# A change to a kernel

A Trainium2 kernel in raw Bass. Each change is traced through the code before it is run; then its result is given, and at the end why.

## The inputs

From the reference program:

~~~python
kernel_name = 'mk_gnn_resnorm_d2_gnn_r8_2a0757'
~~~

The reference program's inputs, by name, type and shape:

~~~text
x: float32 [12500, 128]
src: int32 [200000]
dst: int32 [200000]
edge_attr_128: float32 [200000, 128]
L0_gnn_W_l: float32 [128, 128]
L0_gnn_W_r: float32 [128, 128]
L0_gnn_att: float32 [4, 32]
L0_gnn_bias: float32 [128]
L0_gnn_ln_gamma: float32 [128]
L0_gnn_ln_beta: float32 [128]
L1_gnn_W1: float32 [128, 128]
L1_gnn_b1: float32 [128]
L1_gnn_W2: float32 [128, 128]
L1_gnn_b2: float32 [128]
~~~

## The kernel

This version passes the check below. Parts that the changes do not touch are left out, as marked.

~~~python
from contextlib import ExitStack
import concourse.bass as bass
from concourse import mybir
F32 = mybir.dt.float32
I32 = mybir.dt.int32
ALU = mybir.AluOpType
ACT = mybir.ActivationFunctionType
AX = mybir.AxisListType
P = 128
D = 128
H = 4
C = D // H
T = 8
G = P * T
U = 4
UP = 10
R = 5
HC = C + 1
WC = H * HC + H
NA = 48
# ... lines 21 to 25 left out
EXTRA = 0
LAST = 2
REAL = 12500
SPAN = 2 * P
# ... lines 30 to 32 left out
class Group:
# ... lines 34 to 37 left out
    def times(self, a, b=0):
        return a * self.c + b if self.j is None else self.j * (self.u * a) + (a * self.c + b)
# ... lines 40 to 42 left out
    def at_least(self, n):
        return self.j is not None or self.c >= n
# ... lines 45 to 54 left out
def sweep(eng, groups, step, ends=None, layer=0, back=1):
# ... lines 56 to 67 left out
def walk(eng, tag, groups, step, back, extra=0, wants=()):
# ... lines 69 to 95 left out
def wait_alone(eng, waits, sem, value):
    eng.wait_ge(sem, value)
    eng.sem_inc(waits, 1)
class Chain:
    def __init__(self, eng, sem):
        self.eng, self.sem, self.base, self.n = eng, sem, 0, 0
    def at(self, base, n=0):
        self.base, self.n = base, n
    def mark(self, ins):
        self.n += 1
        ins.then_inc(self.sem, 1)
    def link(self, ins):
        self.mark(ins)
        self.eng.wait_ge(self.sem, self.base + self.n)
def build(nc, a, out, edges, groups, blocks):
    nodes, real = blocks * P, REAL
    pairs = blocks // 2
# ... lines 113 to 116 left out
    with ctx:
# ... lines 118 to 122 left out
        xr_table = nc.dram_tensor("xr_table", (nodes + P, D), F32, kind="Internal").ap()
        sums_table = nc.dram_tensor("sums_table", (nodes + P, WC), F32, kind="Internal").ap()
# ... lines 125 to 128 left out
        iota_i = sb("iota_i", [P, P], I32)
        node_row = sb("node_row", [P, P])
        ids_i = sb("ids_i", [P, blocks], I32)
        node_id = sb("node_id", [P, blocks])
# ... lines 133 to 135 left out
        att_col = sb("att_col", [P, 1])
        att_heads = sb("att_heads", [P, NA])
        first_row = sb("first_row", [1, P])
# ... lines 139 to 144 left out
        ends_i = sb("ends_i", [1, 2 * groups], I32)
        firsts = sb("firsts", [P, groups])
        first_f = sb("first_f", [1, groups])
        ones = sb("ones", [1, P])
        spans = sb("spans", [1, 2 * groups], I32)
        starts = sb("starts", [1, groups + EXTRA + 2], I32)
        spots = groups // U + LAST
        homes = sb("homes", [1, spots + 2], I32)
# ... lines 153 to 156 left out
        dst_near = [sb(f"dst_near{s}", [P, T + 2], I32) for s in range(U)]
        dst_row = [sb(f"dst_row{s}", [P, G + T], I32) for s in range(U)]
# ... lines 159 to 163 left out
        prod = sb("prod", [P, T, D])
        wmsg = [sb(f"wmsg{s}", [P, T, WC]) for s in range(2)]
        win = sb("win", [P, WC])
        dst_big, dst_rel = [sb(f"dst_big{s}", [P, T + 2]) for s in range(2)], sb("dst_rel", [P, T])
# ... lines 168 to 174 left out
        r_exp, first_node = sb("r_exp", [P, H]), sb("first_node", [P, U])
# ... lines 176 to 193 left out
        firsts_bank = pA[0][:, 0:groups]
# ... lines 195 to 197 left out
        def S(name):
            if name not in sems:
                sems[name] = nc.alloc_semaphore(name)
            return sems[name]
# ... lines 202 to 211 left out
        xr_rows = xr_table[0:nodes, :].rearrange("(q p b) d -> p q (b d)", b=2, p=P)
# ... lines 213 to 219 left out
        ring_x, ring_a = row_slots[0:2 * R], row_slots[2 * R:3 * R]
        ring_b = (slots(edge_of[0]) + slots(edge_of[1]))[0:R]
        ring_w = (slots(edge_of[0], DW) + slots(edge_of[1], DW))[0:R]
        ring_c = (slots(node_of[0]) + slots(node_of[1]))[0:R]
        ring_d = (slots(dst_row[0]) + slots(dst_row[1]))[0:R]
        ring_e = (slots(dst_row[2]) + slots(dst_row[3]))[0:R]
        def split(t):
            return t[:, :, :].rearrange("p (q b) k -> p q b k", b=2)
        xr_pair, e_self_pair, sums_pair = split(xr[:, 0:blocks, :]), split(e_self), split(sums)
        xr_of = xr[:, 0:blocks, :].rearrange("p (q b) d -> p q (b d)", b=2)
        def heads_of(t):
            return t.rearrange("p b (h c) -> p b h c", h=H)
        def two(t):
            return t[:, :].unsqueeze(1).to_broadcast([P, 2, D])
        with nc.Block() as block:
            @block.sync
            def _(sp):
                for t, n in ((w_lr[:, 0:D], "W_l"), (w_lr[:, DW:DW + D], "W_r")):
                    sp.dma_start(t, a[n]).then_inc(S("products_in"), 16)
                def load(q):
                    if q.at_least(2 * R):
                        sp.wait_ge(S("x_taken"), q.times(1, 1 - 2 * R))
                    s = q.c % (2 * R)
                    sp.dma_start(ring_x[s], x_pair[q.times(1)]).then_inc(S(f"x_in{s}"), 16)
                def store(q):
# ... lines 245 to 251 stand in the diff
                for g in range(AHEAD):
                    sp.dma_start(src_idx[g][:, :], bass.AP(a["src"].tensor, g * G, [[T, P], [1, T]]))\
                      .then_inc(S(f"src_in0{g}"), 16)
                node_loop(sp, pairs, [(load, 0), (store, 7)])
            @block.gpsimd
            def _(pool):
# ... lines 258 to 261 left out
                pool.iota(iota_i[:, :], pattern=[[1, P]], base=0, channel_multiplier=0).then_inc(S("iota_ready"), 1)
                pool.iota(ids_i[:, :], pattern=[[P, blocks]], base=0, channel_multiplier=1)\
                    .then_inc(S("iota_ready"), 1)
                def add_linear(q):
                    pool.wait_ge(S("self_summed"), q.times(1, 1))
                    e_of = e_self_pair[:, q.times(1)]
                    pool.tensor_tensor(e_of, e_of, ring_w[q.c % R][:, :, D:DW], ALU.add).then_inc(S("e_made"), 1)
                node_loop(pool, pairs, [(add_linear, 0)])
            @block.tensor
            def _(pe):
                pe.wait_ge(S("ident_ready"), 1)
                def across(q):
                    pe.wait_ge(S(f"x_in{q.c % (2 * R)}"), q.use(16, 16, 2 * R))
                    if q.at_least(2):
                        pe.wait_ge(S("xT_ready"), q.times(1, -1))
                    for b in range(2):
                        ins = pe.transpose((pT1, pT2)[q.c % 2][:, b * P:(b + 1) * P], ring_x[q.c % (2 * R)][:, b, :],
                                           ident[:, :])
                    ins.then_inc(S("x_taken"), 1)
                def product(q):
                    pe.wait_ge(S("xT_ready"), q.times(1, 1))
                    if not q.at_least(1):
                        pe.wait_ge(S("products_in"), 32)
                        pe.wait_ge(S("linear_ready"), 1)
                    if q.at_least(2):
                        pe.wait_ge(S("xr_ready"), q.times(1, -1))
                        pe.wait_ge(S("self_added"), q.times(1, -1))
                    for b in range(2):
# ... lines 290 to 298 stand in the diff
                act.dma_start(att_col[:, :], a["att"].rearrange("(p o) -> p o", o=1)).then_inc(S("att_in"), 16)
                act.preload_act_table_set("natural_log_exp_and_others")
                act.wait_ge(S("eps_made"), 1)
                act.activation(warm[:, :], eps[:, :], ACT.Copy).then_inc(S("act_ready"), 1)
                ends = a["dst"][1:1 + groups * G].rearrange("(o g e) -> o g e", o=1, e=G)
                end_of = ends_i[:, :].rearrange("o (g k) -> o g k", k=2)
# ... lines 305 to 312 stand in the diff
                    n = min(P, nodes - first)
                    act.dma_start(x1_table[first:first + n, :], win[0:n, 0:D]).then_inc(S("pad_out"), 16)
                def copy_xT(q):
                    act.wait_ge(S("x_taken"), q.times(1, 1))
                    pT = (pT1, pT2)[q.c % 2]
                    act.activation(ring_a[q.c % R], pT[:, 0:2 * P].rearrange("p (b n) -> p b n", b=2), ACT.Copy)\
                       .then_inc(S("xT_ready"), 1)
                def copy_out(q):
                    s = q.c % R
                    act.wait_ge(S("lr_ready"), q.times(1, 1))
                    if q.at_least(R):
                        act.wait_ge(S(f"xl_out{s}"), q.use(16, 0, R))
                        act.wait_ge(S("e_made"), q.times(1, 1 - R))
# ... lines 326 to 328 left out
                node_loop(act, pairs, [(copy_xT, 0), (copy_out, 1)])
                act.wait_ge(S("act_ready"), 1)
                act.wait_ge(S("pad_out"), 16 + 16 * -(-(nodes - real) // P))
            @block.vector
            def _(v):
                done = 0
                def link(ins):
                    nonlocal done
                    done += 1
                    ins.then_inc(S("node_chain"), 1)
                    v.wait_ge(S("node_chain"), done)
                v.memset(eps[:, :], EPS).then_inc(S("eps_made"), 1)
                v.memset(win[:, :], 0.0).then_inc(S("zeros_ready"), 1)
# ... lines 342 to 344 left out
                link(v.tensor_tensor(att_part, w_lr[:, 0:D], att[:, :], ALU.mult))
                link(v.tensor_reduce(w_lr[:, D:DW], att_part.rearrange("p (h c) -> p h c", h=H), AX.X, ALU.add))
                link(v.tensor_scalar(w_lr[:, D:DW], w_lr[:, D:DW], GAT_SLOPE, None, ALU.mult))
                v.sem_inc(S("linear_ready"), 1)
                link(v.tensor_scalar(att[:, :], att[:, :], 1.0 - GAT_SLOPE, None, ALU.mult))
                v.memset(one[:, :], 1.0)
                v.memset(zero[:, :], 0.0)
                v.memset(step_pen[:, :], -BIG)
# ... lines 353 to 401 stand in the diff
                    v.wait_ge(S("xr_ready"), n)
                    r = lr_bank[q.c % 2][:, :, DW:DW + D]
                    v.tensor_tensor(h_self, ring_w[q.c % R][:, :, 0:D], r, ALU.add).then_inc(S("self_added"), 1)
                    v.wait_ge(S("self_added"), n)
                    v.scalar_tensor_tensor(h_self, h_self, 0.0, two(att), ALU.max, ALU.mult).then_inc(S("self_weighed"), 1)
                def sum_self(q):
# ... lines 408 to 427 stand in the diff
            if "xl" in tables:
                for s in range(R):
                    eng.wait_ge(S(f"xl_out{s}"), 16 * (pairs // R))
# ... lines 431 to 439 left out
        def sums_of(k0, k1):
            return msets[:, k0:k1, at_sums:at_sums + 2 * WC].rearrange("p f (b k) -> p f b k", b=2)
# ... lines 442 to 446 left out
        def at_rows(table, eng, start, width):
            at = eng.snap(start, min_val=0, max_val=nodes - SPAN)
            return bass.AP(table.tensor, at * width, [[2 * width, P], [1, 2 * width]])
# ... lines 450 to 481 left out
        def load_sums(act, start, k, landed):
            act.dma_start(piece(k, at_sums, 2 * WC), at_rows(sums_table, act, start, WC)).then_inc(S(landed), 16)
# ... lines 484 to 530 left out
        def variances(v, k0, k1, tag, n):
# ... lines 532 to 539 left out
            v.tensor_scalar(st[:, :, :, 8], st[:, :, :, 7], EPS, None, ALU.add).then_inc(S(f"{tag}_var_eps"), 1)
# ... lines 541 to 543 left out
        def refine(v, k0, k1, tag, n):
# ... lines 545 to 547 left out
            v.tensor_tensor(square, guess, guess, ALU.mult).then_inc(S(f"{tag}_square"), 1)
            v.wait_ge(S(f"{tag}_square"), n)
            v.scalar_tensor_tensor(square, square, -0.5, st[:, :, :, 8], ALU.mult, ALU.mult).then_inc(S(f"{tag}_error"), 1)
            v.wait_ge(S(f"{tag}_error"), n)
            v.scalar_tensor_tensor(guess, square, 1.5, guess, ALU.add, ALU.mult).then_inc(S(f"{tag}_root"), 1)
# ... lines 553 to 556 left out
        def load_group(sp, g):
            s = g.c % U
            sp.wait_ge(S("dst_taken0"), g.times(1, 1))
            sp.dma_start(dst_near[s][:, :], bass.AP(a["dst"].tensor, g.times(G), [[T, P], [1, T + 2]]))\
              .then_inc(S(f"near_in0{s}"), 16)
            sp.dma_start(dst_row[s][:, 0:G + 2], bass.AP(a["dst"].tensor, g.times(G), [[0, P], [1, G + 2]]))\
              .then_inc(S(f"row_in0{s}"), 16)
        def load_sources(sp, g):
            s = g.c % U
            sp.wait_ge(S("src_taken0"), g.times(1, 2))
            sp.dma_start(src_idx[s][:, :], bass.AP(a["src"].tensor, g.times(G), [[T, P], [1, T]]))\
              .then_inc(S(f"src_in0{s}"), 16)
        with nc.Block() as block:
            @block.sync
            def _(sp):
                base, n, n_more, home = (sp.alloc_register(r) for r in ("sp_base", "sp_n", "sp_n_more", "sp_home"))
                sp.reg_mov(n_more, 0)
                def window(first):
                    rows_at = sp.snap(first, min_val=0, max_val=nodes - 1)
                    return bass.AP(xr_table.tensor, rows_at * D, [[D, P], [1, D]])
                def step(g, near):
                    if g.j is None and g.c >= groups:
                        return
                    if merge_phase(g) == 3:
                        m = merge_of(g)
                        sp.load([home], homes[0:1, bass.ds(m.times(1), 1)])
                        wait_alone(sp, sp_waits, S("e_out"), 16)
                        wait_alone(sp, sp_waits, S("m_residual"), m.times(1, 1))
                        load_rows(sp, home, 0, "m_rows_in")
                    s = g.c % U
# ... lines 587 to 592 stand in the diff
                    def further():
                        sp.reg_add(base, base, P)
                        sp.reg_add(n_more, n_more, 1)
                        wait_alone(sp, sp_waits, S("xr_more_used"), sp.snap(n_more, min_val=1, max_val=1 << 20))
                        sp.dma_start(xr_more[:, :], window(base)).then_inc(S("xr_more_in"), 16)
# ... lines 598 to 603 stand in the diff
                for k in range(LAST):
                    load_rows(sp, last_homes[k], 1 + k, "last_rows_in")
                for s in range(BACK):
                    sp.wait_ge(S(f"rows_free0{s}"), groups // U + 1)
                    sp.dma_start(src_idx[s][:, :], bass.AP(a["src"].tensor, s * G, [[T, P], [1, T]]))\
                      .then_inc(S(f"src_in1{s}"), 16)
            @block.gpsimd
            def _(pool):
                tables_stored(pool, ("xl",))
                with pool.Fori(0, groups // U) as j:
                    for s in range(U):
                        wait_alone(pool, pool_waits, S(f"src_in0{s}"), j * 16 + 16)
                        wait_alone(pool, pool_waits, S(f"rows_free0{s}"), j + 1)
                        for t in range(T):
                            pool.indirect_dma_start(rows[s][:, t, 0:DW], None, xl_table[:, :],
                                                    bass.IndirectOffsetOnAxis(ap=src_idx[s][:, t:t + 1], axis=0))\
                                .then_inc(S(f"gathered0{s}"), 16)
            @block.tensor
            def _(pe):
# ... lines 623 to 627 left out
                pe.sem_inc(S("xr_more_used"), 1)
                pe.sem_inc(S("node_more_used"), 1)
                pe.sem_inc(S("edge_more_used"), 1)
                pe.sem_inc(S("m_residual"), 1)
# ... lines 632 to 639 left out
                def targets(g, span):
# ... lines 641 to 645 left out
                    def further():
# ... lines 647 to 652 left out
                        pe.sem_inc(S("node_more_used"), 1)
# ... lines 654 to 671 left out
                def sum_up(g, span):
# ... lines 673 to 679 left out
                    def further():
# ... lines 681 to 684 left out
                        pe.sem_inc(S("summed"), 1)
# ... lines 686 to 689 left out
                    if not (g.j is None and g.c + 2 >= groups):
                        ins = turn_pens(g + 2)
                    ins.then_inc(S("summed"), 1)
                def pick_last(g):
                    wait_alone(pe, pe_waits, S("win_ready"), count(n_win))
                    pe.matmul(pick, last_node[:, g.c % U:g.c % U + 1], win[:, :], start=True, stop=True)\
# ... lines 696 to 706 left out
                def step(g, near):
                    more = not (g.j is None and g.c >= groups)
                    beyond = not (g.j is None and g.c + 1 >= groups)
                    if not g.at_least(1):
# ... lines 711 to 716 stand in the diff
                    if more:
                        pe.wait_ge(S("run_ready"), g.times(1, 1))
                        run_h = by_head(run)
# ... lines 720 to 730 left out
                    if g.at_least(1):
# ... lines 732 to 734 left out
                    if not g.at_least(1):
                        turn_pens(g + 1).then_inc(S("first_turned"), 1)
                    if g.at_least(1):
# ... lines 738 to 740 left out
                sweep(pe, groups, step, spans)
            @block.scalar
            def _(act):
                n, n_win, n_out, node = (act.alloc_register(r) for r in ("act_n", "act_n_win", "act_n_out", "act_node"))
                act.reg_mov(n_win, 0)
                act.reg_mov(n_out, 0)
# ... lines 747 to 753 stand in the diff
                    act.dma_start(t[:, :], a[of]).then_inc(S("late_in"), 16)
                act.dma_start(b1[:, :], a["b1"].rearrange("(p o) -> p o", o=1)).then_inc(S("late_in"), 16)
                act.dma_start(e_table.rearrange("(q p b) h -> p q (b h)", p=P, b=2),
                              e_self[:, :, :].rearrange("p (q b) h -> p q (b h)", b=2)).then_inc(S("e_out"), 16)
                def merge_load(m):
                    wait_alone(act, act_waits, S("win_out"), count(n_out) + 16)
                    load_sums(act, home, 0, "m_sums_in")
                def next_home(m):
                    act.load([home], homes[0:1, bass.ds(m.times(1, 1), 1)])
# ... lines 763 to 768 left out
                def merge_out(m, k, start):
                    act.wait_ge(S("m_b_offset"), m.times(1, 1))
                    act.wait_ge(S("x1_out"), m.times(16, 16))
# ... lines 772 to 780 stand in the diff
                        act.wait_ge(S("h_ready"), g.times(2, half + 1))
                        act.activation(relu_h[0][:, k:k + 4, :], h, ACT.Relu, scale=1.0 - GAT_SLOPE)\
                           .then_inc(S("relu_ready"), 1)
# ... lines 784 to 786 left out
                def keep(g, span, between):
                    def visit(k):
# ... lines 789 to 791 left out
                        act.wait_ge(S("win_out"), count(n_out))
                        act.activation(win[:, :], pA[k][:, 0:WC], ACT.Copy).then_inc(S("win_ready"), 1)
                        if k == 0 and not (g.j is None and g.c + 2 >= groups):
# ... lines 795 to 798 left out
                        at = act.snap(node, min_val=0, max_val=nodes - 1)
                        act.dma_start(bass.AP(sums_table.tensor, at * WC, [[WC, P], [1, WC]]), win[:, :])\
                           .then_inc(S("win_out"), 16)
# ... lines 802 to 814 left out
                def enlarge(g):
                    act.wait_ge(S(f"near_in0{g.c % U}"), g.use(16, 16))
                    act.activation(dst_big[g.c % 2][:, :], dst_near[g.c % U][:, :], ACT.Copy, scale=BIG).then_inc(S("big_made"), 1)
# ... lines 818 to 830 left out
                def step(g, near):
                    later = not (g.j is None and g.c + 2 >= groups)
                    if not g.at_least(1):
                        for first in (g, g + 1):
                            enlarge(first)
                            distance(first)
                            node_one_hot(first)
# ... lines 838 to 844 left out
                    if not (g.j is None and g.c + 1 >= groups):
# ... lines 846 to 848 left out
                    def exp_now():
                        if not (g.j is None and g.c >= groups):
# ... lines 851 to 857 left out
                    if g.at_least(1):
                        keep(g + -1, near(g + -1), exp_now)
                    else:
# ... lines 861 to 866 stand in the diff
                    if merge_phase(g) == 4:
                        merge_out(merge_of(g), 0, home)
                        next_home(merge_of(g))
                sweep(act, groups, step, spans)
                last_homes = act_last[:] = [act.alloc_register(f"act_home{k}") for k in range(LAST)]
                act.load(last_homes, homes[0:1, spots - LAST:spots])
                act.reg_add(n_out, n_out, 16)
                wait_alone(act, act_waits, S("win_out"), count(n_out))
# ... lines 875 to 877 left out
            def _(v):
# ... lines 879 to 883 left out
                for s in range(U):
                    v.sem_inc(S(f"rows_free0{s}"), 1)
                v.sem_inc(S("dst_taken0"), U)
                v.sem_inc(S("src_taken0"), U)
# ... lines 888 to 897 stand in the diff
                    first, ids = first_node[:, s:s + 1], dst_row[s][:, 1:1 + G].rearrange("n (p t) -> n p t", t=T)
                    def further():
# ... lines 900 to 902 left out
                        v.tensor_scalar(first, first, float(P), None, ALU.add).then_inc(S("more_chain"), 1)
                        v.wait_ge(S("more_chain"), count(n_hide))
                        v.tensor_scalar(in_tiles(node_more), ids, first, None, ALU.is_equal).then_inc(S("node_more_made"), 1)
# ... lines 906 to 908 left out
                    v.tensor_tensor(last_node[:, s:s + 1], first, dst_row[s][:, G:G + 1], ALU.is_equal)
                def prepare(g):
                    big = dst_big[g.c % 2]
                    v.wait_ge(S("big_made"), g.times(1, 1))
                    v.tensor_tensor(by_head(step_pen)[:, :, 1:T], big[:, 1:T].unsqueeze(1).to_broadcast([P, H, T - 1]),
                                    big[:, 2:T + 1].unsqueeze(1).to_broadcast([P, H, T - 1]), ALU.subtract)\
                     .then_inc(S("src_taken0"), 1)
                    v.tensor_scalar(pen_first[g.c % 2][:, :], big[:, 1:T + 1], big[:, 0:1], -1.0, ALU.subtract, ALU.mult)
                    v.tensor_scalar(pen_last[g.c % 2][:, :], big[:, 1:T + 1], big[:, T + 1:T + 2], None, ALU.subtract)
                    v.tensor_tensor(is_last[g.c % 2][:, :], big[:, 1:T + 1], big[:, 2:T + 2], ALU.not_equal)\
                     .then_inc(S("pens_made"), 1)
                def maxima(g):
# ... lines 921 to 923 left out
                    v.tensor_tensor(by_head(logit), by_head(products), linear, ALU.add).then_inc(S("logits_made"), 1)
# ... lines 925 to 927 left out
                    v.tensor_tensor_scan(run[:, ::-1], step_pen[:, :0:-1], fwd[:, ::-1], -BIG,
                                         ALU.add, ALU.max).then_inc(S("run_ready"), 1)
                def weigh(g):
# ... lines 931 to 933 left out
                    v.tensor_tensor(heads[:, :, :, 0:C], rows[s][:, :, 0:D].rearrange("p t (h c) -> p t h c", h=H),
                                    weights.rearrange("p h t -> p t h").unsqueeze(3).to_broadcast([P, T, H, C]), ALU.mult)\
                     .then_inc(S(f"rows_free0{s}"), 1)
                def carry(g):
                    if g.at_least(1):
# ... lines 939 to 941 left out
                        v.tensor_tensor(by(carried), by(pick), r_exp[0:1, :].unsqueeze(2).to_broadcast([1, H, HC]),
                                        ALU.mult).then_inc(S("carried_made"), 1)
                        v.wait_ge(S("carried_made"), g.times(1, 1))
                        v.tensor_tensor(first_message, first_message, carried[:, 0:H * HC], ALU.add)
                def across(g):
# ... lines 947 to 949 left out
                    v.tensor_tensor_scan(carry_f[:, 1:P + 1], row_pen[:, 0, :], pT1[0:H, 0:P], carry_f[:, 0:1],
                                         ALU.add, ALU.max)
                    v.tensor_tensor_scan(carry_b[:, P - 1::-1], row_pen[:, 1, ::-1], pT1[0:H, 2 * P - 1:P - 1:-1],
# ... lines 953 to 959 stand in the diff
                                                        near_row.unsqueeze(1).to_broadcast([P, T, P]), ALU.is_equal)
                    def further():
# ... lines 962 to 965 left out
                        v.tensor_scalar(dst_rel[:, :], dst_rel[:, :], -float(P), None, ALU.add)\
# ... lines 967 to 970 left out
                def shift(g):
                    w = wmsg[g.c % 2]
                    v.wait_ge(S("carry_back"), g.times(1, 1))
                    v.tensor_tensor(from_f[:, :, :], back[:, 0:H].unsqueeze(2).to_broadcast([P, H, T]),
                                    pen_first[g.c % 2][:, :].unsqueeze(1).to_broadcast([P, H, T]), ALU.add)
                    soft.link(v.tensor_tensor(from_b[:, :, :], back[:, H:2 * H].unsqueeze(2).to_broadcast([P, H, T]),
                                              pen_last[g.c % 2][:, :].unsqueeze(1).to_broadcast([P, H, T]), ALU.add))
                    soft.link(v.tensor_tensor(top[:, :, :], from_f[:, :, :], by_head(run), ALU.max))
                    soft.link(v.tensor_tensor(top[:, :, :], top[:, :, :], from_b[:, :, :], ALU.max))
                    v.tensor_tensor(w[:, :, H * HC:WC], top[:, :, :].rearrange("p h t -> p t h"),
                                    is_last[g.c % 2][:, :].unsqueeze(2).to_broadcast([P, T, H]), ALU.mult)
                    v.tensor_tensor(shifted[:, :, T], from_f[:, :, 0], top[:, :, 0], ALU.subtract)
                    v.tensor_tensor(shifted[:, :, 0:T], by_head(logit), top[:, :, :], ALU.subtract)\
# ... lines 984 to 1010 left out
                def clear_neighbours(m):
                    n = (blocks + 1) * P - m.c * clear if m.j is None else clear
                    v.tensor_copy(neigh_t[:, bass.ds(m.times(clear), min(n, clear))], zero[:, :].to_broadcast([P, min(n, clear)]))
                def step(g, near):
# ... lines 1015 to 1022 stand in the diff
                        maxima(g)
                    if not (g.j is None and g.c + 1 >= groups):
                        further_one_hots(g + 1, near(g + 1))
                    if g.at_least(1):
# ... lines 1027 to 1029 left out
                    if not (g.j is None and g.c + 2 >= groups):
                        first_of(g + 2)
                    if g.at_least(1):
                        edge_one_hot(last, near(last))
                    if not (g.j is None and g.c + 1 >= groups):
# ... lines 1035 to 1070 left out
        with nc.Block() as block:
# ... lines 1072 to 1080 left out
            def _(act):
# ... lines 1082 to 1087 left out
                for f in range(LAST):
                    wait_alone(act, act_waits, S("last_made"), 1 + f)
                    wait_alone(act, act_waits, S("x1_out"), 16 * (spots - LAST + 1 + f))
                    act.dma_start(at_rows(x1_table, act, act_last[f], D), piece(1 + f, at_out)).then_inc(S("x1_out"), 16)
                wait_alone(act, act_waits, S("x1_out"), 16 * spots + 16)
                n64 = act.alloc_register("act_n64")
                act.reg_mov(n64, 64)
                def rest_scales(start, n, n16):
# ... lines 1096 to 1099 left out
                    act.sem_inc(S("rest_ready"), 1)
# ... lines 1101 to 1113 left out
            def _(v):
# ... lines 1115 to 1149 left out
                def rest_steps(start, n, n16):
                    links = [0]
                    def link(ins):
                        links[0] += 1
                        ins.then_inc(S(f"rest_link{links[0]}"), 1)
                        wait_alone(v, v_waits, S(f"rest_link{links[0]}"), n())
                    wait_alone(v, v_waits, S("rest_ready"), n())
                    link(weights_in(v, 0, 1, link))
                    v.sem_inc(S("rest_exp_in"), 1)
# ... lines 1159 to 1188 left out
        with nc.Block() as block:
            @block.sync
            def _(sp):
                sp.dma_start(dst_all, bass.AP(a["dst"].tensor, 1, [[T, P], [G, groups], [1, T]])).then_inc(S("dsts_in"), 16)
# ... lines 1193 to 1195 left out
                def load(g, parts=P):
                    s = g.c % U
                    sp.wait_ge(S("neigh_summed"), g.times(1, 1))
                    if g.at_least(BACK):
                        sp.dma_start(src_idx[s][:, :], bass.AP(a["src"].tensor, g.times(G), [[T, P], [1, T]]))\
                          .then_inc(S(f"src_in1{s}"), 16)
                    src = bass.AP(a["edge_attr"].tensor, g.times(G * D), [[T * D, parts], [1, T * D]])
                    sp.dma_start(attr[s][0:parts].rearrange("p t d -> p (t d)"), src).then_inc(S(f"attr_in{s}"), 16)
# ... lines 1204 to 1226 left out
            def _(pe):
                n, n_sum = pe.alloc_register("pe1_n"), pe.alloc_register("pe1_n_sum")
                pe.reg_mov(n_sum, 0)
                pe.sem_inc(S("neigh_summed"), U)
# ... lines 1231 to 1236 left out
                pe.sem_inc(S("x1_used"), U)
                pe.sem_inc(S("z_made"), 2)
# ... lines 1239 to 1283 left out
            def _(act):
                act.sem_inc(S("normed"), 1)
                act.sem_inc(S("rows_out"), 32)
# ... lines 1287 to 1317 left out
                act.sem_inc(S("left_done"), 1)
                def finish_left(start, n, n16):
# ... lines 1320 to 1329 left out
                    act.sem_inc(S("left_done"), 1)
                left_over(act, "act1l", finish_left, left, P)
            @block.vector
            def _(v):
# ... lines 1334 to 1336 left out
                v.sem_inc(S("added"), U)
                v.sem_inc(S("hT_made"), 1)
                v.sem_inc(S("act_made"), 1)
# ... lines 1340 to 1354 left out
                def mark_further(g, span):
                    def further():
                        v.reg_add(n_sum, n_sum, 1)
                        v.reg_add(at, at, P)
                        v.tensor_scalar(rel_more, rel_more, -float(P), None, ALU.add).then_inc(S("rel_more"), 1)
# ... lines 1360 to 1362 left out
                        v.tensor_tensor(nodes_from(at), nodes_from(at), more_bank, ALU.add).then_inc(S("more_added"), 1)
# ... lines 1364 to 1368 left out
                def add(g, span):
# ... lines 1370 to 1373 left out
                def hidden(of, start, ready):
                    v.scalar_tensor_tensor(of, across_bank, 2.0, nodes_from(start), ALU.mult, ALU.add).then_inc(S(ready), 1)
                def leaky_of(of, ready):
                    v.scalar_tensor_tensor(of, of, MLP_SLOPE, z_bank, ALU.mult, ALU.max).then_inc(S(ready), 1)
# ... lines 1378 to 1428 left out
def kernel(**inputs):
# ... lines 1430 to 1433 left out
    src, dst = np.asarray(inputs["src"]), np.asarray(inputs["dst"])
    n, edges = x.shape[0], src.shape[0]
    blocks = -(-(n + 1) // (2 * UP * P)) * 2 * UP
    groups = -(-edges // (U * G)) * U
# ... lines 1438 to 1457 left out
~~~

## The check

Each version is built for the chip and then run in the instruction-level simulator with its race detector on. The run must end, and the outputs must be finite and agree with the reference within bounds. A version can fail by a data race, a semaphore race, a deadlock, NaN or inf, wrong values, a read of memory that it has not written, or a refusal by the build. The simulator fills memory that was never written with NaN and refuses most reads of bytes that still belong to an earlier tile. The race detector takes semaphore waits and drains, with what follows from them, as order. Queue order serves between TensorE's matmuls and transposes, except in the row-tile case below; on another engine it does not order a compute instruction's write after an earlier compute instruction's read, whatever the distance. It also counts as data races, when nothing orders them, two engines on one PSUM bank and 32-partition quadrant, reads included; two matmuls from different row tiles of one tiling mode into one bank and quadrant; and two Pool instructions in which different Q7 cores both read or both write the same 16 partitions, the cores being counted from each operand's start partition. A wait on an engine's compute instruction covers its earlier compute instructions. Most reads of SBUF or PSUM bytes last written under another tensor's name are refused, padding included.

## Change 1, to the kernel above

~~~diff
--- before.py
+++ after.py
@@ -245,7 +245,7 @@
                     s = q.c % R
                     sp.wait_ge(S("xl_ready"), q.times(1, 1))
                     sp.dma_start(xl_pair[q.times(1)], ring_w[s]).then_inc(S(f"xl_out{s}"), 16)
-                    if s == R - 1:
+                    if s == R - 1 and q.c % UP < R:
                         sp.wait_ge(S("xr_ready"), q.times(1, 1))
                         sp.dma_start(xr_rows[:, bass.ds(q.times(1, 1 - R), R), :], xr_of[:, bass.ds(q.times(1, 1 - R), R), :])\
                           .then_inc(S("xr_out"), 16)
@@ -290,9 +290,10 @@
                         ins = pe.matmul(lr_bank[q.c % 2][:, b, 0:DW + D], ring_a[q.c % R][:, b, :], w_lr[:, :],
                                         start=True, stop=True)
                     ins.then_inc(S("lr_ready"), 1)
+                    if q.j is None and q.c == 2:
+                        pe.wait_ge(S("first_ready"), 1)
+                        pe.matmul(firsts_bank, ones[:, :], first_f[:, :], start=True, stop=True).then_inc(S("first_spread"), 1)
                 node_loop(pe, pairs, [(across, 0), (product, 1)])
-                pe.wait_ge(S("first_ready"), 1)
-                pe.matmul(firsts_bank, ones[:, :], first_f[:, :], start=True, stop=True).then_inc(S("first_spread"), 1)
             @block.scalar
             def _(act):
                 act.dma_start(att[:, :], a["att"].partition_broadcast(P)).then_inc(S("att_in"), 16)
@@ -305,8 +306,6 @@
                 with nc.allow_non_contiguous_dma(reason="one number of each group"):
                     act.dma_start(end_of[:, :, 0:1], ends[:, :, 0:1]).then_inc(S("ends_in"), 16)
                     act.dma_start(end_of[:, 0:groups - 1, 1:2], ends[:, 0:groups - 1, G - 1:G]).then_inc(S("ends_in"), 16)
-                    act.dma_start(end_of[:, groups - 1:groups, 1:2],
-                                  a["dst"][edges:edges + 1].rearrange("(o g e) -> o g e", o=1, e=1)).then_inc(S("ends_in"), 16)
                 act.wait_ge(S("zeros_ready"), 1)
                 act.dma_start(xr_table[nodes:nodes + P, :], win[:, 0:D]).then_inc(S("pad_out"), 16)
                 for first in range(real, nodes, P):
@@ -353,49 +352,21 @@
                 v.memset(carried[:, :], 0.0)
                 v.memset(carry_f[:, :], -BIG)
                 v.memset(carry_b[:, :], -BIG)
-                def numbers_of_nodes():
-                    v.wait_ge(S("iota_ready"), 2)
-                    v.tensor_copy(node_row[:, :], iota_i[:, :])
-                    link(v.tensor_copy(node_id[:, :], ids_i[:, :]))
-                    link(v.tensor_scalar(first_row[:, :], node_row[0:1, :], 0.0, None, ALU.is_equal))
-                def spans_of_groups():
-                    v.wait_ge(S("ends_in"), 48)
-                    pair_of = [t[:, :].rearrange("o (g k) -> o g k", k=2) for t in (ends_i, spans)]
-                    link(v.tensor_copy(spans[:, :], ends_i[:, :]))
-                    v.memset(ones[:, :], 1.0)
-                    v.tensor_copy(first_f[:, :], pair_of[0][:, :, 0]).then_inc(S("first_ready"), 1)
-                    link(v.tensor_tensor(pair_of[1][:, :, 1], pair_of[0][:, :, 1], pair_of[0][:, :, 0], ALU.subtract))
-                    link(v.tensor_scalar(pair_of[1][:, :, 1], pair_of[1][:, :, 1], 7, None, ALU.arith_shift_right))
-                def starts_of_steps():
-                    passed, limits, step_on = (prod[:, :, :].rearrange("p t d -> p (t d)")[0:1, k:k + groups + EXTRA] for k in (0, 256, 512))
-                    v.memset(limits, -float(real))
-                    v.memset(step_on, -float(P))
-                    link(v.memset(starts[:, 0:1], 0))
-                    link(v.tensor_scalar(limits[:, 0:groups - 1], first_f[:, 1:groups], -1.0, None, ALU.mult))
-                    link(v.tensor_tensor_scan(passed, step_on, limits, 0.0, ALU.add, ALU.max))
-                    v.tensor_scalar(starts[:, 1:groups + EXTRA], passed[:, 0:groups + EXTRA - 1], -float(nodes - P), -1.0,
-                                    ALU.max, ALU.mult)
-                    rest = starts[:, groups + EXTRA + 1:groups + EXTRA + 2]
-                    link(v.tensor_scalar(rest, passed[:, groups + EXTRA - 1:groups + EXTRA], float(real + P - 1), None, ALU.add))
-                    link(v.tensor_scalar(rest, rest, 7, None, ALU.arith_shift_right))
-                    link(v.tensor_scalar(starts[:, groups + EXTRA:groups + EXTRA + 1], passed[:, groups + EXTRA - 1:groups + EXTRA],
-                                         -1.0, None, ALU.mult))
-                def homes_of_merges():
-                    passed, limits, step_on = (prod[:, :, :].rearrange("p t d -> p (t d)")[0:1, k:k + spots] for k in (768, 832, 896))
-                    v.memset(limits, -float(real))
-                    v.memset(step_on, -float(SPAN))
-                    link(v.memset(homes[:, 0:1], 0))
-                    link(v.tensor_scalar(limits[:, 0:groups // U], first_f[:, 0:groups:U], -1.0, None, ALU.mult))
-                    link(v.tensor_tensor_scan(passed, step_on, limits, 0.0, ALU.add, ALU.max))
-                    v.tensor_scalar(homes[:, 1:spots], passed[:, 0:spots - 1], -float(nodes - SPAN), -1.0, ALU.max, ALU.mult)
-                    rest = homes[:, spots + 1:spots + 2]
-                    link(v.tensor_scalar(rest, passed[:, spots - 1:spots], float(real + SPAN - 1), None, ALU.add))
-                    link(v.tensor_scalar(rest, rest, 8, None, ALU.arith_shift_right))
-                    link(v.tensor_scalar(homes[:, spots:spots + 1], passed[:, spots - 1:spots], -1.0, None, ALU.mult))
-                def columns_of_heads():
-                    link(v.memset(att_heads[:, :], 0.0))
-                    for h in range(H):
-                        link(v.tensor_copy(att_heads[C * h:C * (h + 1), h:h + 1], att_col[C * h:C * (h + 1), :]))
+                v.wait_ge(S("iota_ready"), 2)
+                v.tensor_copy(node_row[:, :], iota_i[:, :])
+                link(v.tensor_copy(node_id[:, :], ids_i[:, :]))
+                link(v.tensor_scalar(first_row[:, :], node_row[0:1, :], 0.0, None, ALU.is_equal))
+                v.wait_ge(S("ends_in"), 32)
+                pair_of = [t[:, :].rearrange("o (g k) -> o g k", k=2) for t in (ends_i, spans)]
+                v.memset(ends_i[:, 0:1], 0)
+                v.memset(ends_i[:, 2 * groups - 1:2 * groups], real - 1)
+                link(v.scalar_tensor_tensor(pair_of[0][:, 1:groups, 0], pair_of[0][:, 0:groups - 1, 1], 1.0, pair_of[0][:, 1:groups, 0],
+                                            ALU.add, ALU.min))
+                link(v.tensor_copy(spans[:, :], ends_i[:, :]))
+                v.memset(ones[:, :], 1.0)
+                v.tensor_copy(first_f[:, :], pair_of[0][:, :, 0]).then_inc(S("first_ready"), 1)
+                link(v.tensor_tensor(pair_of[1][:, :, 1], pair_of[0][:, :, 1], pair_of[0][:, :, 0], ALU.subtract))
+                link(v.tensor_scalar(pair_of[1][:, :, 1], pair_of[1][:, :, 1], 7, None, ALU.arith_shift_right))
                 def hidden_self(q):
                     n = q.times(1, 1)
                     h_self = ring_d[q.c % R]
@@ -408,20 +379,11 @@
                     v.wait_ge(S("self_weighed"), q.times(1, 1))
                     v.tensor_reduce(e_self_pair[:, q.times(1)], heads_of(ring_d[q.c % R]), AX.X, ALU.add)\
                      .then_inc(S("self_summed"), 1)
-                    if q.j is None and q.c == 0:
-                        numbers_of_nodes()
-                    if q.j is None and q.c == 2:
-                        spans_of_groups()
                     if q.j is None and q.c == 4:
-                        starts_of_steps()
-                    if q.j is None and q.c == 6:
-                        homes_of_merges()
-                    if q.j is None and q.c == 7:
-                        columns_of_heads()
+                        v.wait_ge(S("first_spread"), 1)
+                        v.tensor_copy(firsts[:, :], firsts_bank)
                 node_loop(v, pairs, [(hidden_self, 0), (sum_self, 1)])
                 v.wait_ge(S("e_made"), pairs)
-                v.wait_ge(S("first_spread"), 1)
-                v.tensor_copy(firsts[:, :], firsts_bank)
         def tables_stored(eng, tables):
             if "xr" in tables:
                 eng.wait_ge(S("xr_out"), 16 * (pairs // R))
@@ -587,6 +549,8 @@
                     load_group(sp, g)
                     span = near(g)
                     if not g.at_least(1):
+                        for q in range(R, pairs, UP):
+                            sp.dma_start(xr_rows[:, q:q + R, :], xr_of[:, q:q + R, :]).then_inc(S("xr_out"), 16)
                         tables_stored(sp, ("xr", "xl"))
                     sp.dma_start(xr_win[s][:, :], window(span[0])).then_inc(S(f"xr_in{s}"), 16)
                     sp.reg_mov(base, span[0])
@@ -598,6 +562,8 @@
                     further_windows(sp, n, span, further)
                     if not (g.j is None and g.c + AHEAD >= groups):
                         load_sources(sp, g + AHEAD)
+                    if not g.at_least(1):
+                        sp.wait_ge(S("homes_made"), 1)
                 sweep(sp, groups, step, spans)
                 last_homes = [sp.alloc_register(f"sp_home{k}") for k in range(LAST)]
                 sp.load(last_homes, homes[0:1, spots - LAST:spots])
@@ -711,6 +677,7 @@
                         turn_pens(g).then_inc(S("first_turned"), 1)
                         sources(g)
                         targets(g, near(g))
+                        pe.wait_ge(S("heads_made"), 1)
                         attend(g)
                     if beyond:
                         sources(g + 1)
@@ -747,7 +714,6 @@
                 count = lambda r: act.snap(r, min_val=1, max_val=1 << 20)
                 home = act.alloc_register("act_home")
                 act.sem_inc(S("x1_out"), 16)
-                act.load([home], homes[0:1, 0:1])
                 for t, of in ((bias, "bias"), (gamma, "gamma"), (beta, "beta"), (b2, "b2")):
                     act.dma_start(t[:, :], a[of].partition_broadcast(P)).then_inc(S("late_in"), 16)
                 for t, of in ((w1, "W1"), (w2, "W2")):
@@ -772,9 +738,13 @@
                     scaled(act, k, piece(k, at_out), out_of_bank[k]).then_inc(S("m_b_normed"), 1)
                     wait_alone(act, act_waits, S("m_b_normed"), m.times(1, 1))
                     act.dma_start(at_rows(x1_table, act, start, D), piece(k, at_out)).then_inc(S("x1_out"), 16)
-                zeros = bass.AP(sums_table.tensor, 0, [[WC, P], [P * WC, blocks + 1], [1, WC]])
-                act.dma_start(zeros, win[:, :].unsqueeze(1).to_broadcast([P, blocks + 1, WC]))\
-                   .then_inc(S("win_out"), 16)
+                pads = [(0, SPAN // P, P)] + [(real, (nodes + P - real) // P, P)]
+                pads.append((nodes + P - (nodes + P - real) % P, 1, (nodes + P - real) % P))
+                for first, deep, parts in pads:
+                    act.dma_start(bass.AP(sums_table.tensor, first * WC, [[deep * WC, parts], [WC, deep], [1, WC]]),
+                                  win[0:parts, :].unsqueeze(1).to_broadcast([parts, deep, WC])).then_inc(S("sums_padded"), 16)
+                act.wait_ge(S("sums_padded"), 16 * len(pads))
+                act.sem_inc(S("win_out"), 16)
                 def relu(g):
                     for half, k in enumerate(range(0, T, 4)):
                         h = ph[0][:, k:k + 4, :]
@@ -861,6 +831,8 @@
                         exp_now()
                         act.wait_ge(S("first_turned"), 2)
                         take_pens()
+                        act.wait_ge(S("homes_made"), 1)
+                        act.load([home], homes[0:1, 0:1])
                     if later:
                         node_one_hot(g + 2)
                         enlarge(g + 2)
@@ -888,10 +860,43 @@
                 soft = Chain(v, S("soft_chain"))
                 v.tensor_copy(near_row, node_row[:, :]).then_inc(S("near_row_made"), 1)
                 v.wait_ge(S("near_row_made"), 1)
+                head = Chain(v, S("head_chain"))
+                link = head.link
+                def heads_and_homes():
+                    link(v.memset(att_heads[:, :], 0.0))
+                    for h in range(H):
+                        link(v.tensor_copy(att_heads[C * h:C * (h + 1), h:h + 1], att_col[C * h:C * (h + 1), :]))
+                    v.sem_inc(S("heads_made"), 1)
+                    passed, limits, step_on = (prod[:, :, :].rearrange("p t d -> p (t d)")[0:1, k:k + spots] for k in (768, 832, 896))
+                    v.memset(limits, -float(real))
+                    link(v.memset(step_on, -float(SPAN)))
+                    link(v.tensor_scalar(limits[:, 0:groups // U], first_f[:, 0:groups:U], -1.0, None, ALU.mult))
+                    link(v.tensor_tensor_scan(passed, step_on, limits, 0.0, ALU.add, ALU.max))
+                    link(v.tensor_scalar(limits, passed, float(SPAN), 0.0, ALU.add, ALU.min))
+                    v.tensor_scalar(homes[:, 0:spots], limits, -1.0, None, ALU.mult)
+                    rest = homes[:, spots + 1:spots + 2]
+                    link(v.tensor_scalar(rest, passed[:, spots - 1:spots], float(real + SPAN - 1), None, ALU.add))
+                    link(v.tensor_scalar(rest, rest, 8, None, ALU.arith_shift_right))
+                    link(v.tensor_scalar(homes[:, spots:spots + 1], passed[:, spots - 1:spots], -1.0, None, ALU.mult))
+                    v.sem_inc(S("homes_made"), 1)
+                def starts_of_steps():
+                    passed, limits, step_on = (prod[:, :, :].rearrange("p t d -> p (t d)")[0:1, k:k + groups + EXTRA] for k in (0, 256, 512))
+                    v.memset(limits, -float(real))
+                    v.memset(step_on, -float(P))
+                    link(v.memset(starts[:, 0:1], 0))
+                    link(v.tensor_scalar(limits[:, 0:groups - 1], first_f[:, 1:groups], -1.0, None, ALU.mult))
+                    link(v.tensor_tensor_scan(passed, step_on, limits, 0.0, ALU.add, ALU.max))
+                    v.tensor_scalar(starts[:, 1:groups + EXTRA], passed[:, 0:groups + EXTRA - 1], -float(nodes - P), -1.0,
+                                    ALU.max, ALU.mult)
+                    rest = starts[:, groups + EXTRA + 1:groups + EXTRA + 2]
+                    link(v.tensor_scalar(rest, passed[:, groups + EXTRA - 1:groups + EXTRA], float(real + P - 1), None, ALU.add))
+                    link(v.tensor_scalar(rest, rest, 7, None, ALU.arith_shift_right))
+                    link(v.tensor_scalar(starts[:, groups + EXTRA:groups + EXTRA + 1], passed[:, groups + EXTRA - 1:groups + EXTRA],
+                                         -1.0, None, ALU.mult))
                 def first_of(g):
                     s = g.c % U
                     v.wait_ge(S(f"row_in0{s}"), g.use(16, 16))
-                    v.tensor_tensor(first_node[:, s:s + 1], node_id[:, 0:1], dst_row[s][:, 1:2], ALU.add)\
+                    v.tensor_tensor(first_node[:, s:s + 1], node_id[:, 0:1], firsts[:, bass.ds(g.times(1), 1)], ALU.add)\
                      .then_inc(S("first_made"), 1)
                 def further_one_hots(g, span):
                     s = g.c % U
@@ -953,7 +958,7 @@
                                          -BIG, ALU.add, ALU.max).then_inc(S("carry_ready"), 1)
                 def edge_one_hot(g, span):
                     s = g.c % U
-                    v.tensor_tensor(dst_rel[:, :], dst_near[s][:, 1:T + 1], dst_row[s][:, 1:2].to_broadcast([P, T]),
+                    v.tensor_tensor(dst_rel[:, :], dst_near[s][:, 1:T + 1], firsts[:, bass.ds(g.times(1), 1)].to_broadcast([P, T]),
                                     ALU.subtract).then_inc(S("dst_taken0"), 1)
                     wait_alone(v, v_waits, S("dst_taken0"), g.times(1, U + 1))
                     one_hot = lambda k: v.tensor_tensor(edge_of[k][:, :, :], dst_rel[:, :].unsqueeze(2).to_broadcast([P, T, P]),
@@ -1015,8 +1020,10 @@
                     last = g + -1
                     more = not (g.j is None and g.c >= groups)
                     if not g.at_least(1):
+                        heads_and_homes()
                         prepare(g)
                         first_of(g)
+                        starts_of_steps()
                         first_of(g + 1)
                         further_one_hots(g, near(g))
                     if more:
~~~

### Trace

1. Hunks in order.
 - sync store: `xr_out` stores restricted to `q.c % UP < R`.
 - tensor: the `firsts_bank` matmul moves into `product` at `q.c == 2`.
 - scalar: third `ends_in` DMA removed.
 - vector, first block: helpers inlined or removed; `ends_i` memsets plus a min; `ends_in` wait 32; `firsts` copied at `q.c == 4`.
 - sync, second block: deferred `xr_rows` stores; wait `homes_made`.
 - tensor: wait `heads_made`.
 - scalar: `home` load moved; zero fill of `sums_table` reduced to `pads` on new `sums_padded`; wait `homes_made`.
 - vector, second block: `head_chain`, `heads_and_homes`, `starts_of_steps`; `first_of` and `edge_one_hot` read `firsts`.

2. Sizes. real = 12500, so blocks = ceil(12501/2560)*20 = 100, nodes = 12800, pairs = 50. Stores in the first block happen at q = 4, 14, 24, 34, 44 (c % 10 = 4), covering 0-4, 10-14, and so on to 40-44. `range(R, pairs, UP)` gives 5, 15, 25, 35, 45, covering 5-9 to 45-49. That is ten stores, 160 on `xr_out`; `tables_stored` waits for 16 * (50 // 5) = 160. The count closes.

3. Does something overwrite `xr` while the deferred stores read it? In the kernel before the change no printed line of the first block waits on `xr_out`; the wait is already this one in `tables_stored` at step 0 of sync. The new DMAs sit directly before it, and the first `xr_win` load comes after it. `neigh_t` may share those bytes, but its declaration and the call of `clear_neighbours` are left out. What can be said is that the second block opens with stores possibly in flight in both versions, and everything derived from `xr_in` follows all ten.

4. `firsts_bank`. Tensor at product(2) waits `first_ready`. Vector raises it before its node loop, after `iota_ready` 2 and `ends_in` 32. Scalar issues both end DMAs before `zeros_ready`, and `linear_ready` is raised earlier in the vector program, so there is no cycle. Vector waits `first_spread` in sum_self(4), which needs only tensor's product(2). `ones` is memset before the copy that carries `first_ready`, and that wait covers earlier vector instructions. Does a node-loop write land in `pA[0]`? The loop writes `pT1`, `pT2` and `lr_bank`; the definitions are left out. `lr_bank` needs 2*(132+128) = 520 words, so presumably two banks each; with pT1 and pT2 that is six of eight, leaving room for pA. It cannot be settled further from the printed lines.

5. `ends_i`. The memsets touch index 0 and index 2*groups-1. The min reads k=1 of groups 0..groups-2 (up to index 2*groups-3) and k=0 of groups 1.., and writes k=0. There is no overlap with the unlinked memsets. The link then covers all three before the copy into `spans`. The last index, no longer loaded by DMA, is written by the memset. All readers are later. Writing after the DMAs is ordered by the wait for 32.

6. Meaning of the min: first_g = min(end_{g-1}+1, dst_first). If both groups share node 500, first = 500. If group g-1 ends at 500 and the next starts at 503, first = 501. Every edge still has dst >= first, and each group's windows run to its end through the span. Windows therefore cover 0..12499 without a hole, the last by `real - 1`. `spans` (the window bases) and `firsts` (the one-hots) come from the same numbers, so bases agree. Node 500 is not overwritten by a window starting at 501.

7. `pads`: (0, 2, 128) covers rows 0-255. (12500, 428//128 = 3, 128) covers 12500-12883. 428 % 128 = 44, so the last starts at 12928-44 = 12884 and covers 12884-12927. Three DMAs give 48; the wait is 16*3 = 48, then `sem_inc(win_out, 16)` supplies what the old DMA supplied. Window stores follow that wait, and `win` is overwritten only after it.

8. Could a merge read an unwritten row now that the middle is not zeroed? Let p_k = -passed_k = min(p_{k-1}+256, first of group 4k), p_0 = 0. New homes[k] = max(p_k - 256, 0). Rows [p_k-256, p_k) lie below the first node of group 4k. Earlier windows wrote them, provided the merge waits on the stores as `merge_load` does with `win_out`. If p_1 = 90, home is 0 and rows 90-255 are window data or pads. The next home is at most p_k because p_{k+1} <= p_k+256, so no row is skipped. homes[spots] = p_last, where the leftover starts. The largest home is 12500-256 = 12244, inside nodes - SPAN = 12544. The unwritten-read suspicion closes on this shift and on the first pad.

9. The merge read against later window writes: old homes[k] = p_{k-1} reached into rows still being stored, so new ranges lie lower; for k=0 both are 0. No new overlap appears.

10. `heads_and_homes`. The `step_on` memset is linked and covers `limits`. The scan follows a link, and the rewrite of `limits` follows the scan's link. The unlinked `homes[:, 0:spots]` write is covered by later links before `sem_inc(homes_made)`. Slices of `prod` are 768, 832, 896 plus about 51 each, disjoint from 0, 256, 512 plus groups used by `starts_of_steps`. `att_heads` copies are each linked, then `heads_made` lets tensor into `attend`. `att_col` arrives on `att_in`; that wait is among left-out lines, and the old `columns_of_heads` had none of its own.

11. Another engine using `prod` early? `relu_h` is written by scalar and its declaration is left out. Scalar's step 0 first goes through `for first in (g, g + 1)` with `distance` and `node_one_hot`, which need `first_node` of group 1. Vector makes that in `first_of(g + 1)`, after `starts_of_steps`, so its increment would cover the scratch work.

12. Waiting cycles: tensor waits `heads_made`, scalar and sync wait `homes_made`. Vector raises both before any wait on another engine's step work, since `near_row_made` is its own. No cycle forms. Scalar loads `home` at step 0, before the first merge. Sync reads `homes` only after its wait. `starts` has no printed reader in the second block.

13. `firsts[:, bass.ds(g.times(1), 1)]` is F32 beside I32 inputs, start partition 0, one column; numbers below 2^24 are exact. The guards `g.c + 2 >= groups` keep the index inside. `firsts` was written in the first block after `first_spread`. The later `dst_row` reload is still released by `dst_taken0` from `edge_one_hot`.

14. No fault follows from the printed lines. The riskiest new access is the merge's read of `sums_table` rows that are no longer zeroed. It is closed by `limits = min(passed + SPAN, 0)` with contiguous windows from the min on `ends_i`. What remains is unseen aliasing of `pA`, `prod` and `xr`. The forecast is a pass.

Verdict before the run: it passes the check (chance of passing: 80 in 100).

### Result

The version passed the check. It also gave the right result on a Trainium2 chip.

## Why change 1 passed

A near version deadlocked:

~~~text
DeadlockException: Deadlock detected!
simulate(): machine quiescent with 12 timeline(s) still parked — deadlock:
  Core 0: SP waits for DVE, DVE waits for SP.
  The program has branches, so an instruction said to be still to come may never run.
  Core 0: SP is stuck at I-1205 (RegisterMove, just before kernel.py:60): homes_made (Sem153) is 0 and must be >= 1. DVE I-3545 (EventSemaphore, just before kernel.py:881) would add 1, but comes 16 instructions after I-3518, where DVE is stuck.
[cut]
~~~

From that version to this one (the hunks that bear on the fault; 2 others are left out):

~~~diff
--- before.py
+++ after.py
@@ -859,7 +861,7 @@
                 v.tensor_copy(near_row, node_row[:, :]).then_inc(S("near_row_made"), 1)
                 v.wait_ge(S("near_row_made"), 1)
-                def constants_of_layers():
-                    head = Chain(v, S("head_chain"))
-                    link = head.link
+                head = Chain(v, S("head_chain"))
+                link = head.link
+                def heads_and_homes():
                     link(v.memset(att_heads[:, :], 0.0))
                     for h in range(H):
@@ -878,4 +880,5 @@
                     link(v.tensor_scalar(homes[:, spots:spots + 1], passed[:, spots - 1:spots], -1.0, None, ALU.mult))
                     v.sem_inc(S("homes_made"), 1)
+                def starts_of_steps():
                     passed, limits, step_on = (prod[:, :, :].rearrange("p t d -> p (t d)")[0:1, k:k + groups + EXTRA] for k in (0, 256, 512))
                     v.memset(limits, -float(real))
@@ -1018,8 +1021,9 @@
                     more = not (g.j is None and g.c >= groups)
                     if not g.at_least(1):
+                        heads_and_homes()
                         prepare(g)
                         first_of(g)
+                        starts_of_steps()
                         first_of(g + 1)
-                        constants_of_layers()
                         further_one_hots(g, near(g))
                     if more:
~~~

The easiest place to break is the new wait at the end of sync's step 0, `sp.wait_ge(S("homes_made"), 1)`. Sync loads group 1's `dst_row` only in step 1, through `load_group`. Vector's `first_of(g + 1)` waits for that load on `row_in01`. So `homes_made` must be raised before `first_of(g + 1)`. The line that keeps it right is `heads_and_homes()`, placed ahead of `prepare(g)`. Of the helper's printed waits, all are `link` waits on vector's own `head_chain`.

The near version called `constants_of_layers()` after `first_of(g + 1)`. Its message has SP waiting for `homes_made`, which is 0, with DVE stuck at I-3518, 16 instructions before the increment I-3545. I-3518 is likely the `first_of(g + 1)` add, which carries the `row_in01` wait. Counting with waits folded into instructions: the `att_heads` memset, four copies, the `heads_made` increment, nine memsets and arithmetic instructions, then `sem_inc(S("homes_made"), 1)` make 16.

`starts_of_steps()` may stay later, since it comes after the increment. The rule is from code and message: an increment may not sit behind a wait that its own waiter feeds only after it has waited for that increment.

The merge rows hold separately: `limits` is min(`passed` + 256, 0), and the first pad writes rows 0 to 255.

The trace in hindsight. Step 12 decided it: "Vector raises both before any wait on another engine's step work". It omitted the `row_in01` edge that makes this placement necessary, and step 14 ranked the merge read as riskier.

Step 9, "so new ranges lie lower", is false as stated: when p_k = p_(k-1) + 256 the homes are equal, and for k = 1 both are 0. Never higher is the true fact.

Step 13, "F32 beside I32 inputs", fits only `edge_one_hot`; `first_of` adds `node_id`, likely F32.

The counts 160, 48, 428, 12884 and 12244 recount correctly. The bank split in step 4 and the scalar dependence in step 11 rest on left-out lines or guesses. The pass settles the doubts about `pA`, `prod` and `xr` for the simulator; the chip run gave right results.

To carry over. When a change adds a wait at the end of one engine's first step, list what the waiter issues only in its next step. Then check that the producer reaches the increment before any wait on those loads.
